# A change to a kernel

A Trainium2 kernel in raw Bass. Each change is traced through the code before it is run; then its result is given, and at the end why.

## The inputs

From the reference program:

~~~python
kernel_name = 'mk_hybrid_d1_jaxref_r8_f02bd1'
~~~

The reference program's inputs, by name, type and shape:

~~~text
L0_attn_a_x: float32 [16, 256, 128]
L0_attn_a_fwd_in_proj_w: float32 [512, 128]
L0_attn_a_fwd_conv_w: float32 [256, 4]
L0_attn_a_fwd_conv_b: float32 [256]
L0_attn_a_fwd_x_proj_w: float32 [40, 256]
L0_attn_a_fwd_dt_proj_w: float32 [256, 8]
L0_attn_a_fwd_dt_proj_b: float32 [256]
L0_attn_a_fwd_A_log: float32 [256, 16]
L0_attn_a_fwd_D: float32 [256]
L0_attn_a_fwd_out_proj_w: float32 [128, 256]
L0_attn_a_bwd_in_proj_w: float32 [512, 128]
L0_attn_a_bwd_conv_w: float32 [256, 4]
L0_attn_a_bwd_conv_b: float32 [256]
L0_attn_a_bwd_x_proj_w: float32 [40, 256]
L0_attn_a_bwd_dt_proj_w: float32 [256, 8]
L0_attn_a_bwd_dt_proj_b: float32 [256]
L0_attn_a_bwd_A_log: float32 [256, 16]
L0_attn_a_bwd_D: float32 [256]
L0_attn_a_bwd_out_proj_w: float32 [128, 256]
L0_attn_a_ln_gamma: float32 [128]
L0_attn_a_ln_beta: float32 [128]
L0_attn_b_ln1_g: float32 [128]
L0_attn_b_ln1_b: float32 [128]
L0_attn_b_ln2_g: float32 [128]
L0_attn_b_ln2_b: float32 [128]
L0_attn_b_att_time_mix: float32 [1, 1, 128]
L0_attn_b_att_combined_mix: float32 [1, 1, 128]
L0_attn_b_time_decay: float32 [128]
L0_attn_b_time_first: float32 [128]
L0_attn_b_Wk: float32 [128, 128]
L0_attn_b_Wv: float32 [128, 128]
L0_attn_b_Wr: float32 [128, 128]
L0_attn_b_Wo: float32 [128, 128]
L0_attn_b_ffn_time_mix: float32 [1, 1, 128]
L0_attn_b_ffn_combined_mix: float32 [1, 1, 128]
L0_attn_b_Fk: float32 [512, 128]
L0_attn_b_Fv: float32 [128, 512]
L0_attn_b_Fr: float32 [128, 128]
L0_ffn_gate_weight: float32 [8, 128]
L0_ffn_ln_gamma: float32 [128]
L0_ffn_ln_beta: float32 [128]
L0_ffn_wi: float32 [8, 128, 512]
L0_ffn_wo: float32 [8, 512, 128]
L0_ffn_conf_w1: float32 [64, 128]
L0_ffn_conf_b1: float32 [64]
L0_ffn_conf_w2: float32 [1, 64]
L0_ffn_conf_b2: float32 [1]
L0_ffn_comp_w: float32 [1, 128]
L0_ffn_comp_b: float32 [1]
~~~

## The kernel

This version passes the check below. Parts that the changes do not touch are left out, as marked.

~~~python
from contextlib import ExitStack
import concourse.bass as bass
from concourse import mybir
F32 = mybir.dt.float32
BF16 = mybir.dt.bfloat16
I32 = mybir.dt.int32
ALU = mybir.AluOpType
ACT = mybir.ActivationFunctionType
AX = mybir.AxisListType
P = 128
BATCH, T, D = 16, 256, 128
NTOK = BATCH * T
TILES = NTOK // P
GROUPS = 8
TG = TILES // GROUPS
QUARTERS = 4
TQ = TILES // QUARTERS
# ... lines 18 to 23 left out
CHUNKS = BATCH // CB
# ... lines 25 to 43 left out
EXPERTS, CAP, FF = 8, 256, 512
# ... lines 45 to 50 stand in the diff
        "D_f0", "D_f1", "D_b0", "D_b1", "ffn_g", "ffn_b", "ln1_g", "ln1_b", "ln2_g", "ln2_b",
        "att_tm", "att_cm", "ffn_tm", "ffn_cm", "decay", "first", "lo_mask", "hi_mask"]
# ... lines 53 to 60 stand in the diff
        sems = {}
        def sem(name):
            if name not in sems:
                sems[name] = ctx.enter_context(nc.semaphore(name))
# ... lines 65 to 71 stand in the diff
        wo = sb("wo", [P, EXPERTS, FT, D])
        w_misc = sb("w_misc", [P, 5120])
# ... lines 74 to 93 stand in the diff
        outproj = w_misc[:, 3488:4000].rearrange("p (r h n) -> p r h n", r=2, h=HALVES)
# ... lines 95 to 98 left out
        spare = [v[:].rearrange("p a b -> p (a b)") if len(v.shape) == 3 else v[:].rearrange("p a b c -> p (a b c)")
# ... lines 100 to 110 left out
        X = [PS[:, 0:2, :], PS[:, 2:4, :]]
        CB1 = PS[:, 4, :]
        G = PS[:, 5, :]
        Y = PS[:, 6:8, :]
        yo = tokn
        def flat(ap):
# ... lines 117 to 132 stand in the diff
        rS = work[:, 3 * NTOK:4 * NTOK]
        wsq = w_misc[:, 0:640].rearrange("p (w n) -> p w n", w=5)
# ... lines 135 to 166 stand in the diff
                                     scale=col("ffn_g"), bias=col("ffn_b")).then_inc(sem(f"e{f}_dT"), 1)
            for e in range(EXPERTS):
# ... lines 169 to 172 left out
                nc.scalar.activation(hT[:, e % 2].rearrange("p i c -> p (i c)"), flat(PS[:, b:b + 2, :]),
# ... lines 174 to 220 stand in the diff
                    pe.wait_ge(sem(f"e{f}_gelu"), e - 1)
                for i in range(FT):
                    last = mm(PS[:, 4 + 2 * (e % 2) + i // 2, CAP * (i % 2):CAP * (i % 2) + CAP],
                              wi[:, e, P * i:P * i + P], dispT[:, CAP * e:CAP * e + CAP], start=True, stop=True)
                last.then_inc(sem(f"e{f}_h"), 1)
# ... lines 226 to 231 stand in the diff
                dve.wait_ge(sem(f"{name}_xm0"), g + 1)
                link(nc.vector.scalar_tensor_tensor(out=xg, in0=xT[:, 2 * g:2 * g + 2, PAD - 1:PAD - 1 + T],
                                                    scalar=prev_w, in1=xg, op0=ALU.mult, op1=ALU.add))
                nc.vector.scalar_tensor_tensor(out=xg, in0=xT[:, 2 * g:2 * g + 2, PAD + 1:PAD + 1 + T],
# ... lines 236 to 320 stand in the diff
                if g % 2 == 0:
                    pe.wait_ge(sem(ready), g // 2 + 1)
                if g >= 2:
                    pe.wait_ge(sem(f"{name}_out"), g - 1)
# ... lines 325 to 327 left out
        def act_turn(act, name, scale, bias):
            for g in range(GROUPS):
                act.wait_ge(sem(f"{name}_in"), g + 1)
                nc.scalar.activation(xT[:, 2 * g:2 * g + 2, PAD:PAD + T],
                                     PS[:, g % 2, :].rearrange("p (b t) -> p b t", b=2), ACT.Identity,
                                     scale=scale, bias=bias).then_inc(sem(f"{name}_out"), 1)
# ... lines 334 to 384 left out
                pe.wait_ge(sem("m_gfree"), number)
# ... lines 386 to 430 left out
        def act_bank(act, u, task):
# ... lines 432 to 442 left out
                    act.wait_ge(sem("m_gfree"), task_number(u, ("back", h, 1)) + 1)
                nc.scalar.activation(sz[:, v % 2, task[1], b], G, ACT.Copy).then_inc(sem("m_gfree"), 1)
            elif kind == "conv":
                nc.scalar.activation(xc[:, v % 2, task[1], b], G, ACT.Identity,
                                     bias=col(f"conv_b_{d}{task[1]}")).then_inc(sem("m_gfree"), 1)
# ... lines 448 to 450 left out
                nc.scalar.activation(raw[:, b], G[0:BC + RANK], ACT.Copy).then_inc(sem("m_gfree"), 1)
            elif kind == "dt":
                h = task[1]
                bias = col(f"dt_b_{d}{h}")
                if v >= 1 and q == 0:
                    act.wait_ge(sem("m_ysum"), STEPS * (v - 1) + STATE * h + 1)
                nc.scalar.activation(aux[h][:, b], G, ACT.Abs, bias=bias)
# ... lines 458 to 465 stand in the diff
            nc.scalar.activation(t2, t2, ACT.Silu).then_inc(sem(done), 1)
# ... lines 467 to 485 left out
            act.wait_ge(sem("m_gfree"), task_number(v - 1 + h, ("dt", h, 1)) + 1)
# ... lines 487 to 490 left out
        def dve_bank(dve, u, task):
            number = task_number(u, task)
            kind, q = task[0], task[-1]
            if kind == "back":
# ... lines 495 to 498 left out
                nc.vector.tensor_tensor(yg[:, h, block512(q)], G, sz[:, w % 2, h, block512(q)], ALU.mult).then_inc(
                    sem("m_gfree"), 1)
# ... lines 501 to 508 stand in the diff
            pool.wait_ge(sem("m_dt"), 2 * v + h + 1)
            if v >= 2:
                pool.wait_ge(sem("m_g"), task_number(v - 1, ("back", h, 1)) + 1)
            nc.gpsimd.tensor_tensor(du[:, v % 2, h], dt[:, v % 2, h], xc[:, v % 2, h], ALU.mult).then_inc(
# ... lines 513 to 515 left out
                dve.wait_ge(sem("m_gfree"), task_number(v - 1, ("xp", 1)) + 1)
# ... lines 517 to 529 left out
        def _(sp):
# ... lines 531 to 533 left out
            for dst, src in (
# ... lines 535 to 537 left out
                (xproj[:, 0], xproj_in[:, 0]), (xproj[:, 1], xproj_in[:, 1]),
# ... lines 539 to 547 stand in the diff
                sp.dma_start(x[:, TQ * q:TQ * q + TQ, :], x_dram[q]).then_inc(sem(f"x_back{q}"), 16)
            sp.wait_ge(sem("m_ysum"), STEPS * UNITS)
            for q in (2, 3):
                sp.dma_start(x[:, TQ * q:TQ * q + TQ, :], x_dram[q]).then_inc(sem(f"x_back{q}"), 16)
# ... lines 552 to 558 left out
            for q in range(QUARTERS):
                sp.wait_ge(sem("e1_x"), q + 1)
                sp.dma_start(out_dram[q], x[:, TQ * q:TQ * q + TQ, :]).then_inc(sem("stored"), 16)
# ... lines 562 to 577 stand in the diff
                    s = STEPS * u + k
# ... lines 579 to 588 left out
                    if k in (8, 16) and u == UNITS - 1:
# ... lines 590 to 610 stand in the diff
                        pool.wait_ge(sem("b_sig"), 1)
# ... lines 612 to 625 stand in the diff
            flat_a = acols[:].rearrange("p r h n -> p (r h n)")
            nc.scalar.activation(flat_a, flat_a, ACT.Exp).then_inc(sem("a_exp"), 1)
# ... lines 628 to 672 left out
                        act_dx(act, u + 1, 0)
# ... lines 674 to 683 stand in the diff
            nc.scalar.activation(small[:, 3:4], small[:, 2:3], ACT.Exp, scale=-1.0)
            nc.scalar.activation(small[:, 4:5], col("first"), ACT.Exp).then_inc(sem("b_ed"), 1)
            for g in range(GROUPS):
                act.wait_ge(sem("t3_out"), g + 1)
                nc.scalar.activation(xm[:, 512 * g:512 * g + 512].rearrange("p (b t) -> p b t", b=2),
                                     xT[:, 2 * g:2 * g + 2, PAD:PAD + T], ACT.Copy,
                                     scale=col("att_tm")).then_inc(sem("b_xm0"), 1)
            for g in range(GROUPS):
# ... lines 692 to 695 left out
                nc.scalar.activation(kS[:, sl], kS[:, sl], ACT.Exp).then_inc(sem("b_exp"), 1)
            act.wait_ge(sem("b_rcopy"), GROUPS)
            nc.scalar.activation(rS, rS, ACT.Sigmoid).then_inc(sem("b_sig"), 1)
            for g in range(GROUPS):
# ... lines 700 to 706 stand in the diff
                nc.scalar.activation(xm[:, 512 * g:512 * g + 512].rearrange("p (b t) -> p b t", b=2),
                                     xT[:, 2 * g:2 * g + 2, PAD:PAD + T], ACT.Copy,
                                     scale=col("ffn_tm")).then_inc(sem("c_xm0"), 1)
# ... lines 710 to 722 left out
        def _(pe):
# ... lines 724 to 765 left out
            for g in range(GROUPS):
                pe.wait_ge(sem("b_sy"), g + 1)
                if g >= 2:
                    pe.wait_ge(sem("b_x2"), g - 1)
                for i in range(TG):
                    t0 = PAD + P * (i % 2)
                    dst = PS[:, g % 2, D * i:D * i + D]
# ... lines 773 to 778 stand in the diff
                if g == 0:
                    pe.wait_ge(sem("t4_out"), GROUPS)
                    pe.wait_ge(sem("b_rcopy"), GROUPS)
# ... lines 782 to 804 left out
        def _(dve):
            chain = [0]
            def link(ins):
# ... lines 808 to 820 stand in the diff
                last = nc.vector.tensor_tensor(convw[:, rev], convw[:, rev], w1, ALU.mult)
            last.then_inc(sem("m_weights"), 1)
            dve.wait_ge(sem("n0_out"), QUARTERS)
# ... lines 824 to 831 left out
            for u in range(UNITS):
# ... lines 833 to 839 left out
                for k in range(STEPS):
# ... lines 841 to 856 left out
                    nc.vector.tensor_tensor_scan(hs[:, s % 3, way], dA[s % 3][:, way], xk[:, way], 0.0,
                                                 ALU.mult, ALU.add).then_inc(sem("m_scan"), 1)
# ... lines 859 to 883 stand in the diff
                link(nc.vector.scalar_tensor_tensor(out=mix[:, 2 * i:2 * i + 1], in0=col(cm), scalar=col("lo_mask"),
# ... lines 885 to 890 left out
            for g in range(GROUPS):
# ... lines 892 to 896 left out
                nc.vector.tensor_tensor(kvS[:, sl], PS[:, 2 + g % 2, :], kS[:, sl], ALU.mult).then_inc(
# ... lines 898 to 904 stand in the diff
                nc.vector.tensor_tensor_scan(a3[:, sl], ed, kvS[:, sl], 0.0, ALU.mult, ALU.add)
# ... lines 906 to 915 left out
            for g in range(GROUPS):
# ... lines 917 to 924 stand in the diff
                nc.vector.tensor_tensor(k2[:, g % 2, 2:4], k2[:, g % 2, 2:4], k2[:, g % 2, 2:4],
                                        ALU.mult).then_inc(sem("b_sqv"), 1)
                dve.wait_ge(sem("b_gate"), g + 1)
                xg = x[:, TG * g:TG * g + TG, :].rearrange("p t d -> p (t d)")
                link(nc.vector.tensor_tensor(sg[:, g % 2, :], sg[:, g % 2, :], PS[:, 4, :], ALU.mult))
# ... lines 930 to 936 stand in the diff
# ... lines 937 to 955 left out
# ... lines 956 to 962 stand in the diff
# ... lines 963 to 969 left out
        "outproj_in": np.stack([w[A + d + "out_proj_w"].T.reshape(HALVES, P, D).transpose(1, 0, 2) for d in dirs],
                               axis=1),
# ... lines 972 to 989 left out
~~~

## The check

Each version is built for the chip and then run in the instruction-level simulator with its race detector on. The run must end, and the outputs must be finite and agree with the reference within bounds. A version can fail by a data race, a semaphore race, a deadlock, NaN or inf, wrong values, a read of memory that it has not written, or a refusal by the build. The simulator fills memory that was never written with NaN and refuses most reads of bytes that still belong to an earlier tile.

## Change 1, to the kernel above

~~~diff
--- before.py
+++ after.py
@@ -45,6 +45,8 @@
 FT = FF // P
 SLOTS = EXPERTS * CAP
 STILES = SLOTS // P
+SE = CAP // P
+ROW = D + 2
 CLAMP = 60.0
 EPS = 1e-5
 COLS = ["conv_b_f0", "conv_b_f1", "conv_b_b0", "conv_b_b1", "dt_b_f0", "dt_b_f1", "dt_b_b0", "dt_b_b1",
@@ -53,8 +55,8 @@
 COL = {n: i for i, n in enumerate(COLS)}
 def layer(nc, x_in, cols_in, alog_in, rows_in, conv_in, inproj_in, xproj_in, dtproj_in, outproj_in, wsq_in,
           fk_in, fv_in, gate_in, wi_in, wo_in, ident_in, sel_in, tri_in, route_in, out):
-    dispatched = nc.dram_tensor("dispatched", (SLOTS + NTOK, D), F32, kind="Internal").ap()
-    expert_rows = nc.dram_tensor("expert_rows", (SLOTS, D), F32, kind="Internal").ap()
+    dispatched = [nc.dram_tensor(f"dispatched{f}", (SLOTS + NTOK, ROW), F32, kind="Internal").ap() for f in range(2)]
+    combined = [nc.dram_tensor(f"combined{f}", (SLOTS + NTOK, D), F32, kind="Internal").ap() for f in range(2)]
     with ExitStack() as ctx:
         def sb(name, shape, dt=F32):
             return ctx.enter_context(nc.sbuf_tensor(name, shape, dt))
@@ -65,7 +67,8 @@
             return sems[name]
         x = sb("x", [P, TILES, D])
         r = sb("r", [P, TILES, D])
-        tokn = sb("tokn", [P, TILES, D])
+        rows_out = sb("rows_out", [P, TILES, ROW])
+        tokn = rows_out[:, :, 0:D]
         xT = sb("xT", [P, BATCH, TP])
         work = sb("work", [P, 4 * NTOK])
         wi = sb("wi", [P, EXPERTS, FF])
@@ -74,20 +77,23 @@
         sel = sb("sel", [96, 2 * STATE, P], BF16)
         ident = sb("ident", [P, P])
         tri = sb("tri", [P, 2, P], BF16)
-        route = sb("route", [P, EXPERTS + 1 + TILES])
+        route = sb("route", [P, EXPERTS + 2 * TILES + STILES])
         cols = sb("cols", [P, len(COLS)])
         rows = sb("rows", [P, 2, D])
         acols = sb("acols", [P, 2, HALVES, STATE])
         gateT = sb("gateT", [P, EXPERTS])
-        small = sb("small", [P, 16])
+        small = sb("small", [P, 9])
         stats = sb("stats", [P, TILES, 6])
         mv = sb("mv", [P, TILES, 2])
-        sd = sb("sd", [P, TILES])
-        rstd = sb("rstd", [P, TILES])
+        var = sb("var", [P, 2, TILES])
+        rstd = sb("rstd", [P, 2, TILES])
+        shift = sb("shift", [P, 2, TILES])
+        minus_half = sb("minus_half", [P, 2, TQ])
         PS = ctx.enter_context(nc.psum_tensor("PS", [P, 8, 512], F32))
-        ecol, negone = small[:, 0:1], small[:, 1:2]
         def col(name):
             return cols[:, COL[name]:COL[name] + 1]
+        def tiles_of(q):
+            return slice(TQ * q, TQ * q + TQ)
         inproj = w_misc[:, 0:1024].rearrange("p (r n) -> p r n", r=2)
         convw = w_misc[:, 1024:3072].rearrange("p (r k n) -> p r k n", r=2, k=TAPS)
         xproj = w_misc[:, 3072:3488].rearrange("p (r h n) -> p r h n", r=2, h=HALVES)
@@ -117,16 +123,15 @@
             return ap.rearrange("p a n -> p (a n)")
         eo = work[:, 0:2048].rearrange("p (s d) -> p s d", s=STILES)
         dispT = work[:, 2048:4096]
-        rowsin = work[:, 4096:6144].rearrange("p (s d) -> p s d", s=STILES)
-        hT = work[:, 6144:8192].rearrange("p (b i c) -> p b i c", b=2, i=FT)
-        tokT = work[:, 8192:9216].rearrange("p (b t) -> p b t", b=2)
-        rt = [work[:, 9216 + 256 * i:9472 + 256 * i].rearrange("p (t e) -> p t e", e=EXPERTS) for i in range(8)]
-        rs = [work[:, 11264 + 32 * i:11296 + 32 * i] for i in range(12)]
+        hT = work[:, 4096:6144].rearrange("p (b i c) -> p b i c", b=2, i=FT)
+        tokT = work[:, 6144:7168].rearrange("p (b t) -> p b t", b=2)
+        slot_rows = work[:, 7168:7168 + STILES * ROW].rearrange("p (s d) -> p s d", s=STILES)
+        rt = [work[:, 9728 + 64 * i:9792 + 64 * i].rearrange("p (t e) -> p t e", e=EXPERTS) for i in range(8)]
+        rs = [work[:, 11264 + 8 * i:11272 + 8 * i] for i in range(12)]
+        got = r
         onehot = sb("onehot", [P, TILES, EXPERTS], BF16)
         put_at = sb("put_at", [P, TILES], I32)
-        get_at = sb("get_at", [P, TILES], I32)
-        weight = sb("weight", [P, TILES])
-        ones = sb("ones", [P, TILES])
+        back_at = sb("back_at", [P, STILES], I32)
         xm = work[:, 0:NTOK]
         kS = work[:, NTOK:2 * NTOK]
         kvS = work[:, 2 * NTOK:3 * NTOK]
@@ -135,32 +140,47 @@
         fk = w_misc[:, 640:1152]
         fv = w_misc[:, 1152:1664].rearrange("p (i n) -> p i n", i=FT)
         edT = w_misc[:, 1664:1664 + CT].rearrange("p (b t) -> p b t", b=CB)
-        a_s, b_s = r, tokn
         k2 = work[:, NTOK:2 * NTOK].rearrange("p (b i t) -> p b i t", b=2, i=FT)
         sg = work[:, 2 * NTOK:2 * NTOK + 1024].rearrange("p (b t) -> p b t", b=2)
         x_dram = x_in.rearrange("(q t p) d -> q p t d", q=QUARTERS, p=P)
         out_dram = out.rearrange("b t d -> (b t) d").rearrange("(q t p) d -> q p t d", q=QUARTERS, p=P)
         SETUP = 15
         block = ctx.enter_context(nc.Block())
+        def logit_bank(q):
+            return PS[:, 2 + q % 2, 0:TQ * EXPERTS].rearrange("p (t e) -> p t e", e=EXPERTS)
+        def count_bank(q):
+            return PS[:, 4 + q % 2, 0:TQ * EXPERTS].rearrange("p (t e) -> p t e", e=EXPERTS)
         def sp_experts(sp, f):
             sp.wait_ge(sem(f"e{f}_put"), 16 * TILES)
-            sp.dma_start(rowsin, dispatched[0:SLOTS, :].rearrange("(s p) d -> p s d", p=P)).then_inc(
-                sem(f"e{f}_rows"), 16)
-            for e in range(EXPERTS):
-                sp.wait_ge(sem(f"e{f}_eo"), e + 1)
-                sp.dma_start(expert_rows[CAP * e:CAP * e + CAP, :].rearrange("(s p) d -> p s d", p=P),
-                             eo[:, 2 * e:2 * e + 2, :]).then_inc(sem(f"e{f}_stored"), 16)
+            for g in range(4):
+                n = EXPERTS // 4
+                src = dispatched[f][CAP * n * g:CAP * n * (g + 1), :].rearrange("(e p i) d -> p e i d", e=n, i=SE)
+                sp.dma_start(slot_rows[:, SE * n * g:SE * n * (g + 1), :].rearrange("p (e i) d -> p e i d", e=n),
+                             src).then_inc(sem(f"e{f}_rows{g}"), 16)
+            sp.wait_ge(sem(f"e{f}_back"), 16 * STILES)
+            src = combined[f][SLOTS:SLOTS + NTOK, :].rearrange("(t p) d -> p t d", p=P)
+            for q in range(QUARTERS):
+                sp.dma_start(got[:, tiles_of(q), :], src[:, tiles_of(q), :]).then_inc(sem(f"e{f}_got{q}"), 16)
         def act_experts(act, f):
-            act_norm(act, f"e{f}a")
-            act_norm(act, f"e{f}b")
-            for g in range(GROUPS):
-                act.wait_ge(sem(f"e{f}_turned"), g + 1)
-                if g >= 2:
-                    act.wait_ge(sem(f"e{f}_logit"), g - 1)
-                nc.scalar.activation(tokT[:, g % 2, :], PS[:, g % 2, :], ACT.Identity, scale=col("ffn_g"),
-                                     bias=col("ffn_b")).then_inc(sem(f"e{f}_tokT"), 1)
-            act.wait_ge(sem(f"e{f}_sub"), 1)
-            nc.scalar.activation(rt[1], rt[0], ACT.Exp).then_inc(sem(f"e{f}_prob"), 1)
+            for i in range(QUARTERS + 2):
+                if f == 0 and i < QUARTERS:
+                    act.wait_ge(sem("n1_shift"), i + 1)
+                    for j in range(TQ * i, TQ * i + TQ):
+                        last = nc.scalar.activation(yo[:, j, :], yo[:, j, :], ACT.Identity,
+                                                    scale=rstd[:, 0, j:j + 1], bias=shift[:, 0, j:j + 1])
+                    last.then_inc(sem("n1_unit"), 1)
+                if 0 <= i - 1 < QUARTERS:
+                    for g in (2 * i - 2, 2 * i - 1):
+                        act.wait_ge(sem(f"e{f}_turned"), g + 1)
+                        if g >= 2:
+                            act.wait_ge(sem(f"e{f}_logit"), g - 1)
+                        nc.scalar.activation(tokT[:, g % 2, :], PS[:, g % 2, :], ACT.Identity, scale=col("ffn_g"),
+                                             bias=col("ffn_b")).then_inc(sem(f"e{f}_tokT"), 1)
+                if 0 <= i - 2:
+                    act.wait_ge(sem(f"e{f}_sub"), i - 1)
+                    if i >= 4:
+                        act.wait_ge(sem(f"e{f}_den"), i - 3)
+                    nc.scalar.activation(rt[2 + i % 2], rt[i % 2], ACT.Exp).then_inc(sem(f"e{f}_prob"), 1)
             for g in range(STILES // TG):
                 act.wait_ge(sem(f"e{f}_din"), g + 1)
                 nc.scalar.activation(dispT[:, 512 * g:512 * g + 512], PS[:, g % 2, :], ACT.Identity,
@@ -174,47 +194,58 @@
                                      ACT.Gelu).then_inc(sem(f"e{f}_gelu"), 1)
         def pe_experts(pe, f):
             mm = nc.tensor.matmul
-            L = PS[:, 2, 0:TILES * EXPERTS].rearrange("p (t e) -> p t e", e=EXPERTS)
-            def logits(g):
-                pe.wait_ge(sem(f"e{f}_tokT"), g + 1)
-                for i in range(TG):
-                    last = mm(L[:, TG * g + i, :], tokT[:, g % 2, P * i:P * i + P], gateT[:], start=True, stop=True)
-                last.then_inc(sem(f"e{f}_logit"), 1)
-            for g in range(GROUPS):
-                if g % 2 == 0:
-                    pe.wait_ge(sem(f"e{f}b_out"), g // 2 + 1)
-                if g >= 2:
-                    pe.wait_ge(sem(f"e{f}_tokT"), g - 1)
-                for i in range(TG):
-                    last = nc.tensor.transpose(PS[:, g % 2, D * i:D * i + D], tokn[:, TG * g + i, :], ident[:])
-                last.then_inc(sem(f"e{f}_turned"), 1)
-                if g >= 1:
-                    logits(g - 1)
-            logits(GROUPS - 1)
-            pe.wait_ge(sem(f"e{f}_onehot"), 1)
-            oh = onehot[:].rearrange("p t e -> p (t e)")
-            mm(PS[:, 3, 0:256], tri[:, 0, :], oh, start=True, stop=True)
-            mm(PS[:, 3, 256:512], tri[:, 1, :], oh, start=True, stop=True).then_inc(sem(f"e{f}_counts"), 1)
-            pe.wait_ge(sem(f"e{f}_rows"), 16)
+            def counts(q):
+                pe.wait_ge(sem(f"e{f}_onehot"), q + 1)
+                if q >= 2:
+                    pe.wait_ge(sem(f"e{f}_index"), q - 1)
+                earlier = count_bank(q)
+                mm(earlier, tri[:, 0, :], onehot[:, tiles_of(q), :], start=True, stop=False)
+                for j in range(TQ * q + TQ - 1):
+                    to = slice(max(j + 1, TQ * q), TQ * q + TQ)
+                    last = mm(earlier[:, to.start - TQ * q:, :], tri[:, 1, :],
+                              onehot[:, j:j + 1, :].broadcast_to([P, to.stop - to.start, EXPERTS]), start=False,
+                              stop=(j == TQ * q + TQ - 2))
+                last.then_inc(sem(f"e{f}_counts"), 1)
+            for q in range(QUARTERS + 1):
+                if q < QUARTERS:
+                    pe.wait_ge(sem(f"e{f}_out"), q + 1)
+                    for g in (2 * q, 2 * q + 1):
+                        if g >= 2:
+                            pe.wait_ge(sem(f"e{f}_tokT"), g - 1)
+                        for i in range(TG):
+                            last = nc.tensor.transpose(PS[:, g % 2, D * i:D * i + D], tokn[:, TG * g + i, :],
+                                                       ident[:])
+                        last.then_inc(sem(f"e{f}_turned"), 1)
+                    if q >= 2:
+                        pe.wait_ge(sem(f"e{f}_sub"), q - 1)
+                    for g in (2 * q, 2 * q + 1):
+                        pe.wait_ge(sem(f"e{f}_tokT"), g + 1)
+                        for i in range(TG):
+                            last = mm(logit_bank(q)[:, TG * (g % 2) + i, :], tokT[:, g % 2, P * i:P * i + P], gateT[:], start=True,
+                                      stop=True)
+                        last.then_inc(sem(f"e{f}_logit"), 1)
+                if q >= 1:
+                    counts(q - 1)
             for g in range(STILES // TG):
+                pe.wait_ge(sem(f"e{f}_rows{g}"), 16)
                 if g >= 2:
                     pe.wait_ge(sem(f"e{f}_dT"), g - 1)
                 for i in range(TG):
-                    last = nc.tensor.transpose(PS[:, g % 2, D * i:D * i + D], rowsin[:, TG * g + i, :], ident[:])
+                    last = nc.tensor.transpose(PS[:, g % 2, D * i:D * i + D], slot_rows[:, TG * g + i, 0:D], ident[:])
                 last.then_inc(sem(f"e{f}_din"), 1)
             def second(e):
                 pe.wait_ge(sem(f"e{f}_gelu"), e + 1)
                 if e == 0:
                     pe.wait_ge(sem("wo_in"), 16)
-                    pe.wait_ge(sem(f"e{f}_index"), 1)
                 if e >= 2:
                     pe.wait_ge(sem(f"e{f}_eo"), e - 1)
-                for s in range(2):
+                for s in range(SE):
                     for i in range(FT):
                         last = mm(PS[:, 2 + e % 2, D * s:D * s + D], hT[:, e % 2, i, P * s:P * s + P],
                                   wo[:, e, i, :], start=(i == 0), stop=(i == FT - 1))
                 last.then_inc(sem(f"e{f}_o"), 1)
             pe.wait_ge(sem("wi_in"), 16)
+            pe.wait_ge(sem(f"e{f}_index"), QUARTERS)
             for e in range(EXPERTS):
                 pe.wait_ge(sem(f"e{f}_dT"), e // 2 + 1)
                 if e >= 2:
@@ -226,6 +257,27 @@
                 if e >= 1:
                     second(e - 1)
             second(EXPERTS - 1)
+        def pool_experts(pool, f):
+            for i in range(QUARTERS + 3):
+                if f == 0 and i < QUARTERS:
+                    pool.wait_ge(sem("n1_unit"), i + 1)
+                    nc.gpsimd.tensor_tensor(yo[:, tiles_of(i), :], yo[:, tiles_of(i), :],
+                                            rows[:, 0:1, :].broadcast_to([P, TQ, D]), ALU.mult).then_inc(
+                        sem("n1_gamma"), 1)
+                if i < QUARTERS:
+                    pool_rstd(pool, f"e{f}", i, slice(0, 2))
+                if 0 <= i - 3:
+                    pool.wait_ge(sem(f"e{f}_index"), i - 2)
+                    for j in range(TQ * (i - 3), TQ * (i - 2)):
+                        nc.gpsimd.indirect_dma_start(
+                            out=dispatched[f], out_offset=bass.IndirectOffsetOnAxis(ap=put_at[:, j:j + 1], axis=0),
+                            in_=rows_out[:, j, :], in_offset=None).then_inc(sem(f"e{f}_put"), 16)
+            for e in range(EXPERTS):
+                pool.wait_ge(sem(f"e{f}_eo"), e + 1)
+                for s in range(SE * e, SE * e + SE):
+                    nc.gpsimd.indirect_dma_start(
+                        out=combined[f], out_offset=bass.IndirectOffsetOnAxis(ap=back_at[:, s:s + 1], axis=0),
+                        in_=eo[:, s, :], in_offset=None).then_inc(sem(f"e{f}_back"), 16)
         def dve_mix(dve, link, name, prev_w, next_w):
             for g in range(GROUPS):
                 xg = xm[:, 512 * g:512 * g + 512].rearrange("p (b t) -> p b t", b=2)
@@ -236,85 +288,107 @@
                                                scalar=next_w, in1=xg, op0=ALU.mult, op1=ALU.add).then_inc(
                     sem(f"{name}_xm"), 1)
         def dve_experts(dve, link, f):
-            dve_norm_stats(dve, link, f"e{f}a", x)
-            dve_norm_apply(dve, link, f"e{f}a", x, r)
-            dve_norm_stats(dve, link, f"e{f}b", r)
-            dve_norm_apply(dve, link, f"e{f}b", r, tokn)
-            L = PS[:, 2, 0:256].rearrange("p (t e) -> p t e", e=EXPERTS)
-            pre = PS[:, 3, 0:256].rearrange("p (t e) -> p t e", e=EXPERTS)
-            tot = PS[:, 3, 256:512].rearrange("p (t e) -> p t e", e=EXPERTS)
-            mx, mx2, rank, keep, slot, den = rs[0:6]
-            own = route[:, EXPERTS + 1:EXPERTS + 1 + TILES]
+            mx, rank, keep, t1, t2, t3, t4, t5 = rs[2:10]
+            token = route[:, EXPERTS:EXPERTS + TILES]
+            own = route[:, EXPERTS + TILES:EXPERTS + 2 * TILES]
+            pri = route[:, 0:EXPERTS].rearrange("p (t e) -> p t e", t=1).broadcast_to([P, TQ, EXPERTS])
             def per_expert(v):
-                return v.rearrange("p (t e) -> p t e", e=1).broadcast_to([P, TILES, EXPERTS])
-            dve.wait_ge(sem(f"e{f}_logit"), GROUPS)
-            link(nc.vector.tensor_reduce(mx, L, AX.X, ALU.max))
-            nc.vector.tensor_tensor(rt[0], L, per_expert(mx), ALU.subtract).then_inc(sem(f"e{f}_sub"), 1)
-            dve.wait_ge(sem(f"e{f}_sub"), 1)
-            pri = route[:, 0:EXPERTS].rearrange("p (t e) -> p t e", t=1).broadcast_to([P, TILES, EXPERTS])
-            link(nc.vector.scalar_tensor_tensor(out=rt[2], in0=rt[0], scalar=0.0, in1=pri, op0=ALU.is_ge,
-                                                op1=ALU.mult))
-            link(nc.vector.tensor_reduce(mx2, rt[2], AX.X, ALU.max))
-            nc.vector.tensor_tensor(onehot[:], rt[2], per_expert(mx2), ALU.is_equal).then_inc(sem(f"e{f}_onehot"), 1)
-            dve.wait_ge(sem(f"e{f}_onehot"), 1)
-            dve.wait_ge(sem(f"e{f}_prob"), 1)
-            link(nc.vector.tensor_reduce(den, rt[1], AX.X, ALU.add))
-            nc.vector.reciprocal(weight[:], den)
-            dve.wait_ge(sem("ones"), 1)
-            dve.wait_ge(sem(f"e{f}_counts"), 1)
-            nc.vector.memset(rt[4][:, 0:1, :], 0.0)
-            link(nc.vector.tensor_copy(rt[3], tot))
-            for e in range(EXPERTS):
-                last = nc.vector.tensor_tensor_scan(rt[4][:, 1:TILES, e], ones[:, 1:TILES], rt[3][:, 0:TILES - 1, e],
-                                                    0.0, ALU.mult, ALU.add)
+                return v.rearrange("p (t e) -> p t e", e=1).broadcast_to([P, TQ, EXPERTS])
+            def choose(q):
+                qs = tiles_of(q)
+                sub, first = rt[q % 2], rs[q % 2]
+                dve.wait_ge(sem(f"e{f}_logit"), 2 * q + 2)
+                link(nc.vector.tensor_reduce(mx, logit_bank(q), AX.X, ALU.max))
+                if q >= 2:
+                    dve.wait_ge(sem(f"e{f}_prob"), q - 1)
+                nc.vector.tensor_tensor(sub, logit_bank(q), per_expert(mx), ALU.subtract).then_inc(sem(f"e{f}_sub"), 1)
+                dve.wait_ge(sem(f"e{f}_sub"), q + 1)
+                link(nc.vector.scalar_tensor_tensor(out=rt[4], in0=sub, scalar=0.0, in1=pri, op0=ALU.is_ge,
+                                                    op1=ALU.mult))
+                link(nc.vector.tensor_reduce(first, rt[4], AX.X, ALU.max))
+                nc.vector.tensor_tensor(onehot[:, qs, :], rt[4], per_expert(first), ALU.is_equal).then_inc(
+                    sem(f"e{f}_onehot"), 1)
+            def place(q):
+                qs = tiles_of(q)
+                first = rs[q % 2]
+                dve.wait_ge(sem(f"e{f}_onehot"), q + 1)
+                dve.wait_ge(sem(f"e{f}_counts"), q + 1)
+                link(nc.vector.tensor_tensor(rt[5], count_bank(q), onehot[:, qs, :], ALU.mult))
+                link(nc.vector.tensor_reduce(rank, rt[5], AX.X, ALU.add))
+                nc.vector.tensor_scalar(keep, rank, float(CAP), None, ALU.is_lt)
+                link(nc.vector.scalar_tensor_tensor(out=t1, in0=first, scalar=-float(CAP), in1=rank, op0=ALU.mult,
+                                                    op1=ALU.add))
+                link(nc.vector.tensor_tensor(t2, t1, token[:, qs], ALU.subtract))
+                link(nc.vector.tensor_tensor(t3, t2, keep, ALU.mult))
+                link(nc.vector.tensor_tensor(t4, t3, own[:, qs], ALU.add))
+                nc.vector.tensor_copy(put_at[:, qs], t4)
+                dve.wait_ge(sem(f"e{f}_prob"), q + 1)
+                nc.vector.tensor_reduce(t5, rt[2 + q % 2], AX.X, ALU.add).then_inc(sem(f"e{f}_den"), 1)
+                dve.wait_ge(sem(f"e{f}_den"), q + 1)
+                link(nc.vector.reciprocal(mx, t5))
+                nc.vector.tensor_tensor(rows_out[:, qs, D + 1], mx, keep, ALU.mult).then_inc(sem(f"e{f}_index"), 1)
+                dve.wait_ge(sem(f"e{f}_index"), q + 1)
+            for i in range(QUARTERS + 3):
+                if i < QUARTERS:
+                    if f == 0:
+                        dve.wait_ge(sem("n1_gamma"), i + 1)
+                        dve.wait_ge(sem("x_beta"), QUARTERS)
+                        link(nc.vector.tensor_tensor(x[:, tiles_of(i), :], x[:, tiles_of(i), :],
+                                                     yo[:, tiles_of(i), :], ALU.add))
+                    dve_stats(dve, link, f"e{f}", x, i)
+                if 0 <= i - 1 < QUARTERS:
+                    dve_apply(dve, f"e{f}", x, tokn, i - 1, 1)
+                if 0 <= i - 2 < QUARTERS:
+                    choose(i - 2)
+                if 0 <= i - 3:
+                    place(i - 3)
+            link(nc.vector.tensor_scalar(shift[:, 1, :], rstd[:, 0, :], 1.0, None, ALU.add))
+            link(nc.vector.tensor_tensor(shift[:, 0, :], mv[:, :, 0], rstd[:, 0, :], ALU.mult))
+            for j in range(TILES):
+                last = nc.vector.tensor_scalar(x[:, j, :], x[:, j, :], shift[:, 1, j:j + 1], shift[:, 0, j:j + 1],
+                                               ALU.mult, ALU.subtract)
             link(last)
-            link(nc.vector.tensor_tensor(rt[5], rt[4], pre, ALU.add))
-            link(nc.vector.tensor_tensor(rt[6], rt[5], onehot[:], ALU.mult))
-            link(nc.vector.tensor_reduce(rank, rt[6], AX.X, ALU.add))
-            link(nc.vector.tensor_scalar(keep, rank, float(CAP), None, ALU.is_lt))
-            nc.vector.tensor_tensor(weight[:], weight[:], keep, ALU.mult)
-            nc.vector.tensor_scalar(slot, mx2, -float(CAP), float(SLOTS), ALU.mult, ALU.add)
-            link(nc.vector.tensor_tensor(rs[6], rank, keep, ALU.mult))
-            link(nc.vector.tensor_tensor(slot, slot, rs[6], ALU.add))
-            nc.vector.tensor_copy(get_at[:], slot)
-            link(nc.vector.tensor_tensor(rs[7], slot, own, ALU.subtract))
-            link(nc.vector.tensor_tensor(rs[8], rs[7], keep, ALU.mult))
-            link(nc.vector.tensor_tensor(rs[9], rs[8], own, ALU.add))
-            nc.vector.tensor_copy(put_at[:], rs[9]).then_inc(sem(f"e{f}_index"), 1)
+            for g in range(4):
+                dve.wait_ge(sem(f"e{f}_rows{g}"), 16)
+            link(nc.vector.tensor_copy(back_at[:], slot_rows[:, :, D]))
             for e in range(EXPERTS):
                 dve.wait_ge(sem(f"e{f}_o"), e + 1)
-                nc.vector.tensor_copy(eo[:, 2 * e:2 * e + 2, :].rearrange("p s d -> p (s d)"),
-                                      PS[:, 2 + e % 2, 0:2 * D]).then_inc(sem(f"e{f}_eo"), 1)
-            link(nc.vector.tensor_tensor(x[:], x[:], r[:], ALU.add))
-            for q in range(QUARTERS):
-                dve.wait_ge(sem(f"e{f}_got{q}"), 16 * TQ)
-                for j in range(TQ * q, TQ * q + TQ):
-                    last = nc.vector.scalar_tensor_tensor(out=x[:, j, :], in0=tokn[:, j, :], scalar=weight[:, j:j + 1],
-                                                          in1=x[:, j, :], op0=ALU.mult, op1=ALU.add)
-                last.then_inc(sem(f"e{f}_x"), 1)
-        def dve_norm_stats(dve, link, name, src, ready=None):
-            for q in range(QUARTERS):
-                if ready:
-                    dve.wait_ge(sem(ready[0]), ready[1](q))
-                for j in range(TQ * q, TQ * q + TQ):
-                    last = nc.vector.bn_stats(stats[:, j, :], src[:, j, :])
-                link(last)
-                for j in range(TQ * q, TQ * q + TQ):
-                    last = nc.vector.bn_aggr(mv[:, j, :], stats[:, j, :])
-                last.then_inc(sem(f"{name}_var"), 1)
-        def act_norm(act, name):
-            for q in range(QUARTERS):
-                act.wait_ge(sem(f"{name}_var"), q + 1)
-                nc.scalar.activation(sd[:, TQ * q:TQ * q + TQ], mv[:, TQ * q:TQ * q + TQ, 1], ACT.Sqrt,
-                                     bias=ecol).then_inc(sem(f"{name}_sd"), 1)
-        def dve_norm_apply(dve, link, name, src, dst):
-            for q in range(QUARTERS):
-                dve.wait_ge(sem(f"{name}_sd"), q + 1)
-                link(nc.vector.reciprocal(rstd[:, TQ * q:TQ * q + TQ], sd[:, TQ * q:TQ * q + TQ]))
-                for j in range(TQ * q, TQ * q + TQ):
-                    last = nc.vector.tensor_scalar(dst[:, j, :], src[:, j, :], mv[:, j, 0:1], rstd[:, j:j + 1],
-                                                   ALU.subtract, ALU.mult)
-                last.then_inc(sem(f"{name}_out"), 1)
+                for i in range(SE):
+                    last = nc.vector.tensor_scalar(eo[:, SE * e + i, :], PS[:, 2 + e % 2, D * i:D * i + D],
+                                                   slot_rows[:, SE * e + i, D + 1:D + 2], None, ALU.mult)
+                last.then_inc(sem(f"e{f}_eo"), 1)
+        def dve_combine(dve, f, q):
+            dve.wait_ge(sem(f"e{f}_got{q}"), 16)
+            nc.vector.tensor_tensor(x[:, tiles_of(q), :], x[:, tiles_of(q), :], got[:, tiles_of(q), :],
+                                    ALU.add).then_inc(sem(f"e{f}_x"), 1)
+        def dve_stats(dve, link, name, src, q):
+            for j in range(TQ * q, TQ * q + TQ):
+                last = nc.vector.bn_stats(stats[:, j, :], src[:, j, :])
+            link(last)
+            for j in range(TQ * q, TQ * q + TQ):
+                last = nc.vector.bn_aggr(mv[:, j, :], stats[:, j, :])
+            link(last)
+            nc.vector.tensor_scalar(var[:, 0, tiles_of(q)], mv[:, tiles_of(q), 1], EPS, None, ALU.add)
+            nc.vector.tensor_scalar(var[:, 1, tiles_of(q)], mv[:, tiles_of(q), 1], 1.0 + EPS, EPS * EPS, ALU.mult,
+                                    ALU.add).then_inc(sem(f"{name}_var"), 1)
+        def pool_rstd(pool, name, q, which):
+            pool.wait_ge(sem(f"{name}_var"), q + 1)
+            nc.gpsimd.tensor_tensor(rstd[:, which, tiles_of(q)], var[:, which, tiles_of(q)], minus_half[:, which],
+                                    ALU.pow).then_inc(sem(f"{name}_rstd"), 1)
+        def dve_apply(dve, name, src, dst, q, which):
+            dve.wait_ge(sem(f"{name}_rstd"), q + 1)
+            for j in range(TQ * q, TQ * q + TQ):
+                last = nc.vector.tensor_scalar(dst[:, j, :], src[:, j, :], mv[:, j, 0:1],
+                                               rstd[:, which, j:j + 1], ALU.subtract, ALU.mult)
+            last.then_inc(sem(f"{name}_out"), 1)
+        def dve_norm(dve, link, name, src, dst, which, before=None):
+            for i in range(QUARTERS + 1):
+                if i < QUARTERS:
+                    if before:
+                        before(i)
+                    dve_stats(dve, link, name, src, i)
+                if i >= 1:
+                    dve_apply(dve, name, src, dst, i - 1, which)
             dve.wait_ge(sem(f"{name}_out"), QUARTERS)
         def pe_turn(pe, name, src, ready):
             for g in range(GROUPS):
@@ -458,8 +532,10 @@
                 nc.scalar.activation(dt[:, v % 2, h, b], G, ACT.Relu, bias=bias).then_inc(sem("m_gfree"), 1)
             else:
                 c = u - 1
-                nc.scalar.activation(yo[:, TQ * c + 4 * q:TQ * c + 4 * q + 4, :].rearrange("p t d -> p (t d)"), G,
-                                     ACT.Copy).then_inc(sem("m_gfree"), 1)
+                if u == 1 and q == 0:
+                    act.wait_ge(sem("slots_empty"), 16 * 6)
+                nc.scalar.activation(yo[:, TQ * c + 4 * q:TQ * c + 4 * q + 4, :],
+                                     G.rearrange("p (t d) -> p t d", d=D), ACT.Copy).then_inc(sem("m_gfree"), 1)
         def act_silu(act, v, t, done):
             act.wait_ge(sem("m_gfree"), task_number(v - 1, ("z", 1, 1)) + 1)
             t2 = t[:, v % 2].rearrange("p h t -> p (h t)")
@@ -501,8 +577,9 @@
             elif kind == "out" and u > CHUNKS:
                 c = u - 1 - CHUNKS
                 dve.wait_ge(sem("m_g"), number + 1)
-                yc = yo[:, TQ * c + 4 * q:TQ * c + 4 * q + 4, :].rearrange("p t d -> p (t d)")
-                nc.vector.tensor_tensor(yc, yc, G, ALU.add).then_inc(sem("m_gfree"), 1)
+                yc = yo[:, TQ * c + 4 * q:TQ * c + 4 * q + 4, :]
+                nc.vector.tensor_tensor(yc, yc, G.rearrange("p (t d) -> p t d", d=D), ALU.add).then_inc(
+                    sem("m_gfree"), 1)
         def pool_softplus(pool, v, h):
             pool.wait_ge(sem("m_sp"), 2 * v + h + 1)
             nc.gpsimd.tensor_tensor(dt[:, v % 2, h], dt[:, v % 2, h], aux[h], ALU.add).then_inc(sem("m_dt"), 1)
@@ -539,9 +616,14 @@
                 (outproj[:, 0], outproj_in[:, 0]), (outproj[:, 1], outproj_in[:, 1]), (dtproj, dtproj_in),
             ):
                 sp.dma_start(dst, src).then_inc(s, 16)
-            sp.wait_ge(sem("r_zero"), 1)
-            sp.dma_start(dispatched[0:SLOTS, :].rearrange("(s p) d -> p s d", p=P), r[:, 0:STILES, :]).then_inc(
-                sem("slots_zeroed"), 16)
+            sp.wait_ge(sem("slots_made"), 1)
+            for f in range(2):
+                sp.dma_start(dispatched[f][0:SLOTS, :].rearrange("(e p i) d -> p e i d", e=EXPERTS, i=SE),
+                             rows_out[:, 0:STILES, :].rearrange("p (e i) d -> p e i d", e=EXPERTS)).then_inc(
+                    sem("slots_empty"), 16)
+                for i in range(2):
+                    sp.dma_start(combined[f][SLOTS * (i + 1):SLOTS * (i + 2), :].rearrange("(s p) d -> p s d", p=P),
+                                 rows_out[:, 0:STILES, 0:D]).then_inc(sem("slots_empty"), 16)
             sp.wait_ge(sem("m_split"), UNITS)
             sp.wait_ge(sem("m_gfree"), task_number(UNITS - 1, ("dt", 1, 1)) + 1)
             for q in range(2):
@@ -562,16 +644,22 @@
             sp.wait_ge(sem("stored"), 16 * QUARTERS)
         @block.gpsimd
         def _(pool):
-            nc.gpsimd.memset(r[:, 0:STILES, :], 0.0).then_inc(sem("r_zero"), 1)
+            nc.gpsimd.memset(minus_half[:], -0.5).then_inc(sem("minus_half"), 1)
+            pool.wait_ge(sem("minus_half"), 1)
             nc.gpsimd.memset(xT[:, :, 0:PAD], 0.0)
             nc.gpsimd.memset(xT[:, :, PAD + T:TP], 0.0).then_inc(sem("pads_zero"), 1)
-            nc.gpsimd.memset(ones[:], 1.0).then_inc(sem("ones"), 1)
+            nc.gpsimd.memset(rows_out[:, 0:STILES, :], 0.0).then_inc(sem("rows_zero"), 1)
+            for q in range(QUARTERS):
+                pool_rstd(pool, "n0", q, 0)
             def add_beta(q):
                 pool.wait_ge(sem(f"x_back{q}"), 16)
                 xq = x[:, TQ * q:TQ * q + TQ, :]
                 nc.gpsimd.tensor_tensor(xq, xq, rows[:, 1:2, :].broadcast_to([P, TQ, D]), ALU.add).then_inc(
                     sem("x_beta"), 1)
             pool.wait_ge(sem("setup_in"), 16 * SETUP)
+            pool.wait_ge(sem("rows_zero"), 1)
+            nc.gpsimd.tensor_copy(rows_out[:, 0:STILES, D], route[:, EXPERTS + 2 * TILES:]).then_inc(
+                sem("slots_made"), 1)
             pool_softplus(pool, 0, 0)
             for u in range(UNITS):
                 for k in range(STEPS):
@@ -590,21 +678,17 @@
                         add_beta((k - 8) // 8)
             for q in (2, 3):
                 add_beta(q)
+            pool.wait_ge(sem("slots_empty"), 16 * 6)
+            nc.gpsimd.tensor_copy(rows_out[:, :, D], route[:, EXPERTS + TILES:EXPERTS + 2 * TILES]).then_inc(
+                sem("own_rows"), 1)
+            pool.wait_ge(sem("own_rows"), 1)
+            for q in range(QUARTERS):
+                pool_rstd(pool, "n1", q, 0)
             for f in range(2):
+                pool_experts(pool, f)
                 if f == 0:
-                    pool.wait_ge(sem("slots_zeroed"), 16)
-                pool.wait_ge(sem(f"e{f}_index"), 1)
-                for j in range(TILES):
-                    nc.gpsimd.indirect_dma_start(
-                        out=dispatched, out_offset=bass.IndirectOffsetOnAxis(ap=put_at[:, j:j + 1], axis=0),
-                        in_=tokn[:, j, :], in_offset=None).then_inc(sem(f"e{f}_put"), 16)
-                pool.wait_ge(sem(f"e{f}_stored"), 16 * EXPERTS)
-                pool.wait_ge(sem(f"e{f}_put"), 16 * TILES)
-                for j in range(TILES):
-                    nc.gpsimd.indirect_dma_start(
-                        out=tokn[:, j, :], out_offset=None, in_=expert_rows,
-                        in_offset=bass.IndirectOffsetOnAxis(ap=get_at[:, j:j + 1], axis=0)).then_inc(
-                        sem(f"e{f}_got{j // TQ}"), 16)
+                    for q in range(QUARTERS):
+                        pool_rstd(pool, "n3", q, 1)
                 if f == 0:
                     for g in range(GROUPS):
                         pool.wait_ge(sem("b_y"), g + 1)
@@ -612,14 +696,14 @@
                         sl = slice(512 * g, 512 * g + 512)
                         nc.gpsimd.tensor_tensor(kvS[:, sl], kvS[:, sl], rS[:, sl], ALU.mult).then_inc(
                             sem("b_sy"), 1)
+                    for q in range(QUARTERS):
+                        pool_rstd(pool, "n4", q, 0)
                     for g in range(GROUPS):
                         pool.wait_ge(sem("b_relu"), 2 * g + 2)
                         nc.gpsimd.tensor_tensor(k2[:, g % 2, 0:2], k2[:, g % 2, 0:2], k2[:, g % 2, 0:2],
                                                 ALU.mult).then_inc(sem("b_sqp"), 1)
         @block.scalar
         def _(act):
-            act.wait_ge(sem("eps"), 1)
-            act_norm(act, "n0")
             act.wait_ge(sem("setup_in"), 16 * SETUP)
             act.wait_ge(sem("pads_zero"), 1)
             act_turn(act, "t0", 1.0, 0.0)
@@ -674,10 +758,7 @@
             act_leave(act, UNITS - 1, 1)
             for task, _ in bank_tasks(UNITS):
                 act_bank(act, UNITS, task)
-            act_norm(act, "n1")
             act_experts(act, 0)
-            act_norm(act, "n2")
-            act_norm(act, "n3")
             act_turn(act, "t3", col("ln1_g"), col("ln1_b"))
             nc.scalar.activation(small[:, 2:3], col("decay"), ACT.Exp).then_inc(sem("b_ed"), 1)
             act.wait_ge(sem("b_ed"), 1)
@@ -700,7 +781,6 @@
                 act.wait_ge(sem("b_att"), g + 1)
                 nc.scalar.activation(r[:, TG * g:TG * g + TG, :].rearrange("p t d -> p (t d)"), PS[:, g % 2, :],
                                      ACT.Copy).then_inc(sem("b_x2"), 1)
-            act_norm(act, "n4")
             act_turn(act, "t4", col("ln2_g"), col("ln2_b"))
             for g in range(GROUPS):
                 act.wait_ge(sem("t4_out"), g + 1)
@@ -773,6 +853,7 @@
                     mm(dst, xT[:, 2 * g + i // 2, t0:t0 + P], ident[:], start=True, stop=False)
                     last = mm(dst, kvS[:, 512 * g + P * i:512 * g + P * i + P], wsq[:, 3, :], start=False, stop=True)
                 last.then_inc(sem("b_att"), 1)
+            pe.wait_ge(sem("b_x2"), GROUPS)
             pe_turn(pe, "t4", tokn, "n4_out")
             for g in range(GROUPS):
                 pe.wait_ge(sem("c_xm"), g + 1)
@@ -808,13 +889,8 @@
                 chain[0] += 1
                 ins.then_inc(sem("dve_chain"), 1)
                 dve.wait_ge(sem("dve_chain"), chain[0])
-            nc.vector.memset(ecol, EPS).then_inc(sem("eps"), 1)
             dA4 = [v.rearrange("p (b t) -> p b t", b=CB) for v in dA]
-            for q in range(QUARTERS):
-                dve.wait_ge(sem(f"x_in{q}"), 16)
-            dve.wait_ge(sem("slots_zeroed"), 16)
-            dve_norm_stats(dve, link, "n0", x)
-            dve_norm_apply(dve, link, "n0", x, r)
+            dve_norm(dve, link, "n0", x, r, 0, before=lambda q: dve.wait_ge(sem(f"x_in{q}"), 16))
             dve.wait_ge(sem("setup_in"), 16 * SETUP)
             for rev in range(2):
                 w1 = inproj[:, rev, 0:INNER].rearrange("p (k n) -> p k n", k=1).broadcast_to([P, TAPS, INNER])
@@ -859,25 +935,19 @@
             for task, _ in bank_tasks(UNITS):
                 dve_bank(dve, UNITS, task)
             dve.wait_ge(sem("m_gfree"), bank_count(UNITS + 1))
-            dve.wait_ge(sem("x_beta"), QUARTERS)
-            dve_norm_stats(dve, link, "n1", yo)
-            for q in range(QUARTERS):
-                dve.wait_ge(sem("n1_sd"), q + 1)
-                tiles = range(TQ * q, TQ * q + TQ)
-                nc.vector.reciprocal(rstd[:, TQ * q:TQ * q + TQ], sd[:, TQ * q:TQ * q + TQ])
-                for j in tiles:
-                    last = nc.vector.scalar_tensor_tensor(out=yo[:, j, :], in0=yo[:, j, :], scalar=mv[:, j, 0:1],
-                                                          in1=rows[:, 0, :], op0=ALU.subtract, op1=ALU.mult)
-                link(last)
-                for j in tiles:
-                    last = nc.vector.scalar_tensor_tensor(out=x[:, j, :], in0=yo[:, j, :], scalar=rstd[:, j:j + 1],
-                                                          in1=x[:, j, :], op0=ALU.mult, op1=ALU.add)
-            link(last)
+            for i in range(QUARTERS + 1):
+                if i < QUARTERS:
+                    dve_stats(dve, link, "n1", yo, i)
+                if i >= 1:
+                    dve.wait_ge(sem("n1_rstd"), i)
+                    nc.vector.scalar_tensor_tensor(out=shift[:, 0, tiles_of(i - 1)], in0=mv[:, tiles_of(i - 1), 0],
+                                                   scalar=-1.0, in1=rstd[:, 0, tiles_of(i - 1)], op0=ALU.mult,
+                                                   op1=ALU.mult).then_inc(sem("n1_shift"), 1)
             dve_experts(dve, link, 0)
-            dve_norm_stats(dve, link, "n2", x, ready=("e0_x", lambda q: q + 1))
-            dve_norm_apply(dve, link, "n2", x, r)
-            dve_norm_stats(dve, link, "n3", r)
-            dve_norm_apply(dve, link, "n3", r, tokn)
+            def combine(q):
+                dve_combine(dve, 0, q)
+                dve.wait_ge(sem("e0_x"), q + 1)
+            dve_norm(dve, link, "n3", x, tokn, 1, before=combine)
             mix = small[:, 5:9]
             for i, (tm, cm) in enumerate((("att_tm", "att_cm"), ("ffn_tm", "ffn_cm"))):
                 link(nc.vector.tensor_scalar(mix[:, 2 * i:2 * i + 1], col(tm), -1.0, 1.0, ALU.mult, ALU.add))
@@ -898,7 +968,8 @@
                     sem("b_kv"), 1)
             dve.wait_ge(sem("b_kv"), GROUPS)
             dve.wait_ge(sem("t3_in"), GROUPS)
-            a3, b3 = (v[:].rearrange("p t d -> p (t d)") for v in (a_s, b_s))
+            a3 = r[:].rearrange("p t d -> p (t d)")
+            b3 = rows_out[:].rearrange("p t d -> p (t d)")[:, 0:NTOK]
             ed = edT.rearrange("p b t -> p (b t)")
             for m in range(CHUNKS):
                 sl = slice(CT * m, CT * m + CT)
@@ -917,8 +988,7 @@
                 sl = slice(512 * g, 512 * g + 512)
                 link(nc.vector.reciprocal(kS[:, sl], kS[:, sl]))
                 nc.vector.tensor_tensor(kvS[:, sl], kvS[:, sl], kS[:, sl], ALU.mult).then_inc(sem("b_y"), 1)
-            dve_norm_stats(dve, link, "n4", r, ready=("b_x2", lambda q: 2 * q + 2))
-            dve_norm_apply(dve, link, "n4", r, tokn)
+            dve_norm(dve, link, "n4", r, tokn, 0, before=lambda q: dve.wait_ge(sem("b_x2"), 2 * q + 2))
             dve_mix(dve, link, "c", mix[:, 2:3], mix[:, 3:4])
             for g in range(GROUPS):
                 dve.wait_ge(sem("b_relu"), 2 * g + 2)
@@ -930,7 +1000,10 @@
                 link(nc.vector.tensor_tensor(xg, xg, sg[:, g % 2, :], ALU.add))
                 nc.vector.tensor_tensor(xg, xg, PS[:, 6, :], ALU.add).then_inc(sem("b_x3"), 1)
             dve.wait_ge(sem("b_x3"), GROUPS)
+            nc.vector.tensor_copy(rows_out[:, :, D], route[:, EXPERTS + TILES:EXPERTS + 2 * TILES])
             dve_experts(dve, link, 1)
+            for q in range(QUARTERS):
+                dve_combine(dve, 1, q)
 def kernel(**inputs):
     import numpy as np
     import ml_dtypes
@@ -956,7 +1029,9 @@
     tri = np.ones((P, 2, P), ml_dtypes.bfloat16)
     tri[:, 0] = np.triu(np.ones((P, P)), 1)
     tok = np.arange(P)[:, None] + P * np.arange(TILES)[None]
-    route = np.concatenate([np.tile(np.arange(EXPERTS, 0, -1), (P, 1)), np.zeros((P, 1)), SLOTS + tok],
+    spare = (CAP * np.arange(EXPERTS)[None, :, None] + SE * np.arange(P)[:, None, None]
+             + np.arange(SE)[None, None]).reshape(P, STILES)
+    route = np.concatenate([np.tile(np.arange(EXPERTS, 0, -1), (P, 1)), tok, SLOTS + tok, spare],
                            axis=1).astype(np.float32)
     arrays = {
         "x_in": w[A + "x"].reshape(NTOK, D),
~~~

### Trace

1. Hunks in order.
- `SE` = 2, `ROW` = 130; `dispatched[f]` (6144×130) and `combined[f]` (6144×128) in DRAM.
- `tokn` (and so `yo`) becomes columns 0:128 of `rows_out`; column 128 is an index, column 129 a weight.
- `route` grows to 8+32+32+16 = 88 columns, `rstd` to [P, 2, 32]; `var`, `shift`, `minus_half` are new; `got = r`; `back_at`.
- `work`: `hT` 4096:6144, `tokT` 6144:7168, `slot_rows` 7168:9248, `rt` 9728:10240, `rs` from 11264. No overlap.
- Expert functions on SP, ACT, PE, POOL, DVE go per quarter: `logit_bank` banks 2/3, `count_bank` banks 4/5.
- Norms: rstd moves to a GpSimd `ALU.pow`.
- `act_bank`/`dve_bank`: 3-D `yo` views, wait on `slots_empty`.
- SP prefill, POOL stream, removed `act_norm` calls, PE wait `b_x2`, DVE stream, `b3` flat over `rows_out`, host `route`.

2. Prefill. POOL memsets `rows_out[:, 0:STILES, :]` (`rows_zero`), waits on it and `setup_in`, writes column 128, raises `slots_made`. SP issues 2×(1+2) = 6 DMAs, total 96. `combined` rows 2048:4096 and 4096:6144 cover the token rows. ACT's first `yo` write waits `slots_empty` 96 at `u == 1 and q == 0`, where `c = 0`. POOL waits 96 before rewriting column 128. Closed; the other `yo` writer of the Mamba phase is `dve_bank`, for `u > CHUNKS`.

3. Values. Slot = 256·(8−first)+rank. `t1` = rank−256·first; `t4` = (`t1`−tok)·keep + 2048+tok, which gives the slot when kept and the token's own row otherwise. The load view `(e p i)` with n = 2 puts row 512g+256e+2p+i in tile 4g+2e+i, matching `spare`. Empty slots scatter into rows below 2048 of `combined`, weight 0, indices unique. The old two norms gave rstd1·rstd2 = 1/sqrt(v(1+eps)+eps²), which is `var[:, 1]`. x+r = x(1+rstd0)−mean·rstd0 matches the `shift` lines. In `counts(0)`, j = 0..6, `to` = j+1:8; in `counts(3)`, j = 0..30, start max(j+1, 24); one `start=True` per bank use. Consistent.

4. Operands. `ALU.pow` in a GpSimd `tensor_tensor`, and a broadcast moving operand in `mm`: the Trainium skill does not say whether the build takes them; left open as a build risk. The POOL operands are all SBUF. `rstd[:, 0, q]` and `minus_half[:, 0]` are both [P, 8]; with `slice(0, 2)` both [P, 2, 8]. Space: `rows_out` adds 256 B, the rest a few hundred bytes; the total cannot be formed.

5. Deadlock in the quarter pipeline, f = 0? DVE i=0 needs `n1_gamma` 1 ← POOL needs `n1_unit` 1 ← ACT i=0 needs `n1_shift` 1, raised earlier. DVE i=1 apply(0) needs `e0_rstd` 1, POOL i=0. i=2 choose(0) needs `logit` 2 ← `tokT` 2 (ACT i=1) ← `turned` ← `e0_out` 1. i=3 needs `n1_gamma` 4 ← POOL i=3, whose gamma precedes its `index` wait; its rstd(3) needs `var` 4 from the same DVE trip. place(0) needs `counts` 1: PE trip q=1 needs `out` 2, `tokT` 4 (ACT i=2), `onehot` 1; `prob` 1 comes from ACT i=2. i=4 choose(2) needs `logit` 6 ← `sub` 1, `tokT` 6 (ACT i=3, after `n1_shift` 4). ACT i=4 waits `sub` 3, `den` 1; i=5 `sub` 4, `den` 2. counts(2) waits `index` 1, counts(3) `index` 2. No cycle.

6. PSUM. Bank 2 rewritten at q=2 after `sub` 1, which follows both reads; bank 4 after `index` 1. `second` writes banks 2/3 and the `h` matmuls banks 4..7 after `index` 4. f=1 entry: banks 0/1 follow `e1_out`, behind `b_x3` 8. `pe.wait_ge(sem("b_x2"), GROUPS)` replaces the order the removed `act_norm(act, "n4")` gave. All ordered.

7. Cross-engine SBUF. `mv`, `rstd[:,0]`, `var` from n1 are overwritten only after `n1_gamma`, behind ACT's reads. `shift[:, 0, :]` is rewritten after `n1_gamma` 4. `back_at` is linked before `eo` increments. `got` writes follow `e{f}_back` 256. For f=1, the last `r` reader is n4 apply, closed by the `n4_out` wait. `e{f}_put` and `e{f}_back` are waited on at full counts only.

8. Same-engine DVE pairs, where `link` is missing. The Trainium skill ("VectorE: DVE Perf Modes") warns that the drain does not make a same-engine read-after-write safe; a wait or an explicit drain is the order the code can give.
- `keep`: unlinked, but `t1`'s link follows before `t3` reads it.
- `put_at`: followed by the `den` wait.
- `first = rs[q % 2]`: place(0) at i=3 follows choose(1); choose(2) writes `rs[0]` at i=4, after place(0)'s `index` wait.
- `onehot` write reads `rt[4]`, `first`; the next writer of `rt[4]` sits behind links.
- `mx`: choose's subtract is waited via `sub`; place's last read via `index`.
- `dve_stats`: final `var` ops read `mv`; later stats carry links.

9. Does the apply complete before the scatter and before `x` is rewritten? apply(3) at i=4 raises `e{f}_out`; choose(2) links follow on the same engine before `index` 4 and before the `x` rewrite. Closed by those links.

10. `b3` spans flat floats 0:4096 of `rows_out`, clobbering column 128 of tiles 0..30. The line `tensor_copy(rows_out[:, :, D], ...)` restores it after `b_x3` 8, before e1 stats links. Its writes over `b3` bytes follow the scan readers through many waits. Does the write to `b3` follow the e0 scatter reads? `e0_put` 512 → `rows` → `got` → `e0_x`, yes. Column 129 of tiles 16..31 is first written in place(q) before the scatter of q. n3 apply into `tokn` follows `got`. No unwritten read found. The old `t3_in` wait still guards `tokn`.

11. Removed waits. `slots_zeroed` guarded `r`, which no longer feeds a DMA. `x_beta` 4 moved into the f=0 loop before the `x` add. `pe.wait index` moved ahead of the `h` matmuls. `negone` is removed; any use in left-out lines cannot be seen. POOL order: n0 rstd needs only `x_in`; n3 rstd follows the scatter issue; `b_sy` precedes n4 rstd, which needs `b_x2` ← `b_att` ← `b_sy`; no cycle. The removed `act_norm(act,"n3")` sat before `act_turn` t3 and the `xm` writes over `eo`/`dispT`: `t3_out` ← `t3_in` ← `n3_out` ← `got` ← `back` 256 orders them. t3 transposes into banks 0/1 follow `dT`, waited at e=6 for 4.

12. n1 loop: stats(i) writes `mv` quarter i, shift reads quarter i−1. The first e0 bn_aggr on quarter 0 follows `n1_gamma` 1. The `x` add of trip 0 is linked. In dve_norm n3, `rstd[:, 1]` rewrites follow the e0 applies; n4's `rstd[:, 0]` follows the `shift` links. Final stores wait `e1_x` q+1 ← `got{q}`.

13. Weighing. No race, cycle, unwritten read or index error follows from the printed lines. The open risks are the build's treatment of GpSimd `pow` and the broadcast `mm` operand, and unseen uses of removed names. The riskiest new access is the scatter of `rows_out[:, j, :]`, closed by `pool.wait_ge(sem(f"e{f}_index"), i - 2)`. The version is expected to pass.

Verdict before the run: it passes the check (chance of passing: 62 in 100).

### Result

The version passed the check.

## Why change 1 passed

A near version failed with a data race:

~~~text
PsumBankConflict: PSUM bank conflict (core 0): PE WRITE(PS) and the earlier DVE READ(PS) both use PSUM bank 2, partitions 0-31, and nothing orders them: the earlier instruction is DVE instruction #856 and engine PE is only synchronized with DVE instructions through #854.
Prior Instruction I-12725 : DVE TensorTensor wait:S[dve_chain]>=26 out=[dt.float32@work_set+9728:[[16384, 128], [1, 64]]] in=[dt.float32@PS_set+1024:[[4096, 128], [1, 64]], dt.float32@work_set+11280:[[16384, 128], [1, 8], [0, 8]]] op=AluOpType.subtract  update:S[e0_sub]++1
[cut]
~~~

From that version to this one (the hunks that bear on the fault; 5 others are left out):

~~~diff
--- before.py
+++ after.py
@@ -147,4 +147,8 @@
         SETUP = 15
         block = ctx.enter_context(nc.Block())
+        def logit_bank(q):
+            return PS[:, 2 + q % 2, 0:TQ * EXPERTS].rearrange("p (t e) -> p t e", e=EXPERTS)
+        def count_bank(q):
+            return PS[:, 4 + q % 2, 0:TQ * EXPERTS].rearrange("p (t e) -> p t e", e=EXPERTS)
         def sp_experts(sp, f):
             sp.wait_ge(sem(f"e{f}_put"), 16 * TILES)
@@ -212,8 +217,10 @@
                                                        ident[:])
                         last.then_inc(sem(f"e{f}_turned"), 1)
+                    if q >= 2:
+                        pe.wait_ge(sem(f"e{f}_sub"), q - 1)
                     for g in (2 * q, 2 * q + 1):
                         pe.wait_ge(sem(f"e{f}_tokT"), g + 1)
                         for i in range(TG):
-                            last = mm(L[:, TG * g + i, :], tokT[:, g % 2, P * i:P * i + P], gateT[:], start=True,
+                            last = mm(logit_bank(q)[:, TG * (g % 2) + i, :], tokT[:, g % 2, P * i:P * i + P], gateT[:], start=True,
                                       stop=True)
                         last.then_inc(sem(f"e{f}_logit"), 1)
@@ -282,6 +289,4 @@
                     sem(f"{name}_xm"), 1)
         def dve_experts(dve, link, f):
-            L = PS[:, 2, 0:256].rearrange("p (t e) -> p t e", e=EXPERTS)
-            earlier = PS[:, 3, 0:256].rearrange("p (t e) -> p t e", e=EXPERTS)
             mx, rank, keep, t1, t2, t3, t4, t5 = rs[2:10]
             token = route[:, EXPERTS:EXPERTS + TILES]
@@ -294,8 +299,8 @@
                 sub, first = rt[q % 2], rs[q % 2]
                 dve.wait_ge(sem(f"e{f}_logit"), 2 * q + 2)
-                link(nc.vector.tensor_reduce(mx, L[:, qs, :], AX.X, ALU.max))
+                link(nc.vector.tensor_reduce(mx, logit_bank(q), AX.X, ALU.max))
                 if q >= 2:
                     dve.wait_ge(sem(f"e{f}_prob"), q - 1)
-                nc.vector.tensor_tensor(sub, L[:, qs, :], per_expert(mx), ALU.subtract).then_inc(sem(f"e{f}_sub"), 1)
+                nc.vector.tensor_tensor(sub, logit_bank(q), per_expert(mx), ALU.subtract).then_inc(sem(f"e{f}_sub"), 1)
                 dve.wait_ge(sem(f"e{f}_sub"), q + 1)
                 link(nc.vector.scalar_tensor_tensor(out=rt[4], in0=sub, scalar=0.0, in1=pri, op0=ALU.is_ge,
~~~

The easiest place to break was the per-quarter routing pipeline, where PE writes one quarter's logits while DVE still reads the previous quarter's. The deciding rule comes from the Trainium skill ("PSUM — Partial Sum Buffer"): two engines on one bank and quadrant collide even at different columns, so the order must be by bank. The message applies the same rule.

The near version kept all logits in `L = PS[:, 2, ...]`. Its message shows the subtract that raises `e0_sub`, with output `work_set+9728` (`rt[0]`), inputs `PS_set+1024` (bank 2, columns 0:64, quarter 0) and `work_set+11280` (`mx`). The PE instruction is cut off; it is likely the quarter 1 logit matmul. That matmul waits on `e0_out` 2, raised by the last apply, which likely is #854; the reduce and the subtract #856 come after it, unordered against PE.

This version alternates banks through `logit_bank(q)`, `PS[:, 2 + q % 2, ...]`. Quarter 1 writes bank 3 while quarter 0 is read from bank 2. Reuse is held by `pe.wait_ge(sem(f"e{f}_sub"), q - 1)`: quarter 2 waits for 1, quarter 3 for 2, and the subtract follows the linked reduce. The alternation without that wait is not run. The pass is a simulator result and settles nothing about the chip.

The trace in hindsight. Step 6 decided it: "Bank 2 rewritten at q=2 after `sub` 1, which follows both reads" holds for every later write of bank 2 only because quarter 1 now goes to bank 3; the near version wrote quarter 1 into bank 2 with no wait on `sub`. Step 13 ranked the scatter as the riskiest access, while the near run points at the logit banks. The result settles step 4's doubts for the build and the simulator (GpSimd `ALU.pow`, the broadcast `mm` operand, space) and step 11's doubt on `negone`. Step 10 ("through many waits", the `b3` scan) and step 11 (removed names) rested on left-out lines.

To carry over. When a stage is split into quarters so that PE writes one quarter while DVE reads another, check which PSUM bank each quarter uses, not which columns. Where their accesses share a partition quadrant, consecutive quarters need different banks or a wait between the read and the next write, and each reuse of a bank on that quadrant needs its last reader known complete to PE, for example through a PE wait on that reader's increment or on that of a later DVE instruction.
